# A change to a kernel

A Trainium2 kernel in raw Bass. Each change is traced through the code before it is run; then its result is given, and at the end why.

## The inputs

From the reference program:

~~~python
kernel_name = 'mk_recurrent_d1_jaxref_r4_8e75fa'
~~~

The reference program's inputs, by name, type and shape:

~~~text
L0_attn_x: float32 [8, 1024, 256]
L0_attn_Wq: float32 [256, 256]
L0_attn_Wk: float32 [256, 256]
L0_attn_Wv: float32 [256, 256]
L0_attn_Wo: float32 [256, 256]
L0_attn_rel_emb: float32 [32, 16]
L0_ffn_router_weight: float32 [8, 256]
L0_ffn_gate_up_proj: float32 [8, 512, 256]
L0_ffn_down_proj: float32 [8, 256, 256]
~~~

## The kernel

This version passes the check below. Parts that the changes do not touch are left out, as marked.

~~~python
from contextlib import ExitStack
import concourse.bass as bass
from concourse import mybir
F32 = mybir.dt.float32
BF16 = mybir.dt.bfloat16
I32 = mybir.dt.int32
U32 = mybir.dt.uint32
ALU = mybir.AluOpType
ACT = mybir.ActivationFunctionType
AX = mybir.AxisListType
P = 128
B, S, D = 8, 1024, 256
H, HD = 16, 16
G = 4
NG = H // G
T = S // P
NT = B * T
KD = D // P
E, F = 8, 256
NU = B * NG
EPS = 1e-5
BIG = 1.0e30
LOWEST = -3.0e38
NBUCKET = 32
NREL = 2 * P + P
QCAP = B * S
NX = 2 * B * S // P + E
DUMMY = E * QCAP
NROW = DUMMY + E * P
QTERM = (0, 0, 0, 1, 1, 2)
KTERM = (0, 1, 2, 0, 1, 0)
NTERM = len(QTERM)
KROWS = NTERM * HD
MROWS = 3
def ahead(nc, ctx, prefix, shapes):
    tensors = {name: ctx.enter_context(nc.sbuf_tensor(prefix + name, shape, F32))
               for name, shape in shapes.items()}
    return {"loaded": ctx.enter_context(nc.semaphore(prefix + "loaded")), **tensors}
def phase_a(nc, x, cst, ffn, att, xs, xT_dram, slots_dram, dl_dram, fvec_dram, frow_dram, tab, unused):
    with ExitStack() as ctx:
        def sb(name, shape, dt=F32):
            return ctx.enter_context(nc.sbuf_tensor("a_" + name, shape, dt))
        def sem(name):
            return ctx.enter_context(nc.semaphore("a_" + name))
        ps = ctx.enter_context(nc.psum_tensor("a_ps", [P, 8, 512], F32))
# ... lines 46 to 121 left out
        CST = 16 * 7
        def pairs(eng, body):
            for j in range(2):
                body(0, j, False)
            with eng.Fori(1, B // 2 - 1) as i:
                for j in range(2):
                    body(i, j, False)
            for j in range(2):
                body(B // 2 - 1, j, j == 1)
# ... lines 131 to 137 left out
            def load(blk, j):
                sp.dma_start(xb[:, j], x[bass.ds(blk * S, S), :].rearrange("(t p) d -> p t d", p=P)
                             ).then_inc(x_loaded[j], 16)
            def store(blk, j):
                sp.wait_ge(xT_ready, blk * 4 + 4)
                sp.dma_start(xT_dram[bass.ds(blk, 1)].rearrange("o p k s -> (o p) k s"),
                             xT[:, j]).then_inc(xT_stored[j], 16)
                sp.wait_ge(slot_ready, blk + 1)
                sp.dma_start(slots_dram[bass.ds(blk, 1)].rearrange("o p s -> (o p) s"),
                             slot[:, j]).then_inc(slot_stored[j], 16)
                sp.dma_start(dl_dram[bass.ds(blk, 1)].rearrange("o p s -> (o p) s"),
                             dl[:, j]).then_inc(slot_stored[j], 16)
# ... lines 150 to 156 left out
            def for_later(blk):
                sp.dma_start(ffn["wgu"][:, bass.ds(blk, 1)], cst["wgu"][:, bass.ds(blk, 1)]).then_inc(ffn["loaded"], 16)
                sp.dma_start(ffn["wd"][:, bass.ds(blk, 1)], cst["wd"][:, bass.ds(blk, 1)]).then_inc(ffn["loaded"], 16)
                share = 2 * H // B
                sp.dma_start(frow_dram[bass.ds(blk * share, share)],
                             fvec_dram[bass.ds(blk * share, share), :].unsqueeze(1).to_broadcast([share, P, NREL])
                             ).then_inc(f_stored, 16)
# ... lines 164 to 186 left out
            def scatter(blk, j):
                pool.wait_ge(xn_ready, blk * T + T)
                pool.wait_ge(slot_ready, blk + 1)
                pool.sem_inc(ppassed, 1)
                for c in range(2):
                    for t in range(T):
                        nc.gpsimd.indirect_dma_start(
                            xs[:, :], bass.IndirectOffsetOnAxis(ap=slot[:, j, c * T + t:c * T + t + 1], axis=0),
                            xn[:, j, t, :], None).then_inc(scattered[j], 16)
# ... lines 196 to 208 left out
        def _(act):
            def root(blk):
                act.wait_ge(var_ready, blk + 1)
                nc.scalar.activation(sd[:], var[:], ACT.Sqrt).then_inc(sd_ready, 1)
            root(0)
            def block_(i, j, last):
                blk = i * 2 + j
                if not isinstance(i, int) or i:
                    act.wait_ge(xT_stored[j], i * 16)
                for c in range(4):
                    act.wait_ge(xnT_psum, blk * 4 + c + 1)
                    nc.scalar.copy(xT[:, j, :, c * 256:(c + 1) * 256],
                                   ps[:, c % 2, :].rearrange("p (k s) -> p k s", k=KD)
                                   ).then_inc(xT_ready, 1)
                    if c == 2 and not last:
                        root(blk + 1)
            pairs(act, block_)
        @block.vector
        def _(v):
            n = [0]
            V = nc.vector
            def seq(ins):
                ins.then_inc(dve, 1)
                n[0] += 1
                v.wait_ge(dve, base[0] + n[0])
                return ins
# ... lines 235 to 351 left out
        def _(pe):
            M = nc.tensor
# ... lines 354 to 392 left out
def phase_b(nc, cst, ffn, att, frow_dram, xs, ys, tab):
    U = 4
    with ExitStack() as ctx:
        def sb(name, shape, dt=F32):
            return ctx.enter_context(nc.sbuf_tensor("b_" + name, shape, dt))
        def sem(name):
            return ctx.enter_context(nc.semaphore("b_" + name))
        ps = ctx.enter_context(nc.psum_tensor("b_ps", [P, 8, 512], F32))
# ... lines 401 to 421 left out
        def fixed(t):
            return isinstance(t, int)
        def loop(eng, body):
            for j in range(U):
                body(0, j)
            with eng.Fori(1, NX // U - 1) as i:
                for j in range(U):
                    body(i, j)
            for j in range(U):
                body(NX // U - 1, j)
# ... lines 432 to 434 left out
            def body(i, j):
                t = i * U + j
                if not fixed(t) or t >= U:
                    sp.wait_ge(xT_psum, t - U + 1)
                row = nc.sync.value_load(tab[0:1, 0, bass.ds(t, 1)], min_val=0, max_val=NROW - P)
                sp.dma_start(xt[:, j, :], xs[bass.ds(row, P), :]).then_inc(x_loaded[j], 16)
# ... lines 441 to 456 left out
        def _(pool):
            def body(i, j):
                t = i * U + j
                pool.wait_ge(y_ready, t + 1)
                pool.dma_start(ys[bass.ds(t * P, P), :], y[:, j % 2, :]).then_inc(y_stored[j % 2], 16)
            loop(pool, body)
            for n in range(2):
                pool.wait_ge(y_stored[n], 16 * (NX // 2))
        @block.tensor
        def _(pe):
            M = nc.tensor
            pe.wait_ge(ffn["loaded"], 16 * 2 * E)
            def transpose_x(i, jj):
                t, j = i * U + jj, jj % U
                pe.wait_ge(x_loaded[j], (i + jj // U) * 16 + 16)
                if not fixed(t) or t >= 2:
                    pe.wait_ge(xT_ready, t - 1)
                for k in range(KD):
                    ins = M.transpose(xt_ps[:, j % 2, k * P:(k + 1) * P], xt[:, j, k * P:(k + 1) * P], ident[:])
                ins.then_inc(xT_psum, 1)
            def gate_up(t, j, e):
                pe.wait_ge(xT_ready, t + 1)
                if not fixed(t) or t >= 2:
                    pe.wait_ge(h_ready, t - 1)
                for k in range(KD):
                    ins = M.matmul(gu_ps[:, j % 2, :], xT[:, j % 2, k, :],
                                   wgu[:, bass.ds(e, 1), k, :].rearrange("p o n -> p (o n)"),
                                   start=(k == 0), stop=(k == KD - 1))
                ins.then_inc(gu_psum, 1)
            def transpose_h(t, j):
                pe.wait_ge(h_ready, t + 1)
                if not fixed(t) or t >= 2:
                    pe.wait_ge(hT_ready, t - 1)
                for k in range(KD):
                    ins = M.transpose(ht_ps[:, j % 2, k * P:(k + 1) * P], h[:, j % 2, k * P:(k + 1) * P], ident[:])
                ins.then_inc(hT_psum, 1)
            def down(t, j, e):
                pe.wait_ge(hT_ready, t + 1)
                if not fixed(t) or t >= 2:
                    pe.wait_ge(y_ready, t - 1)
                for k in range(KD):
                    ins = M.matmul(y_ps[:, j % 2, 0:D], hT[:, j % 2, k, :],
                                   wd[:, bass.ds(e, 1), k, :].rearrange("p o n -> p (o n)"),
                                   start=(k == 0), stop=(k == KD - 1))
                ins.then_inc(y_psum, 1)
            def expert(t):
                return nc.tensor.value_load(tab[0:1, 1, bass.ds(t, 1)], min_val=0, max_val=E - 1)
            def body(i, j):
                t = i * U + j
                if not fixed(t) or t < NX - 1:
                    transpose_x(i, j + 1)
                gate_up(t, j, expert(t))
                if not fixed(t) or t >= 1:
                    transpose_h(t - 1, (j - 1) % U)
                if not fixed(t) or t >= 2:
                    down(t - 2, (j - 2) % U, expert(t - 2))
# ... lines 513 to 518 left out
        def _(act):
            def copy_x(t, j):
                act.wait_ge(xT_psum, t + 1)
                if not fixed(t) or t >= 2:
                    act.wait_ge(gu_psum, t - 1)
                nc.scalar.copy(xT[:, j % 2].rearrange("p k s -> p (k s)"),
                               xt_ps[:, j % 2, 0:D]).then_inc(xT_ready, 1)
            def tanh(t, j):
                act.wait_ge(gu_psum, t + 1)
                if not fixed(t) or t >= 2:
                    act.wait_ge(ga_ready, t - 1)
                nc.scalar.activation(th[:, j % 2, :], gu_ps[:, j % 2, 0:F], ACT.Tanh,
                                     scale=0.5).then_inc(th_ready, 1)
            def copy_h(t, j):
                act.wait_ge(hT_psum, t + 1)
                if not fixed(t) or t >= 2:
                    act.wait_ge(y_psum, t - 1)
                nc.scalar.copy(hT[:, j % 2].rearrange("p k s -> p (k s)"),
                               ht_ps[:, j % 2, 0:F]).then_inc(hT_ready, 1)
            def body(i, j):
                t = i * U + j
                if not fixed(t) or t < NX - 1:
                    copy_x(t + 1, (j + 1) % U)
                tanh(t, j)
                if not fixed(t) or t >= 1:
                    copy_h(t - 1, (j - 1) % U)
# ... lines 545 to 548 left out
        def _(v):
            V = nc.vector
            def swiglu(t, j):
                v.wait_ge(th_ready, t + 1)
                V.scalar_tensor_tensor(out=ga[:, j % 2, :], in0=th[:, j % 2, :], scalar=1.0,
                                       in1=gu_ps[:, j % 2, 0:F], op0=ALU.add, op1=ALU.mult).then_inc(ga_ready, 1)
                v.wait_ge(ga_ready, t + 1)
                if not fixed(t) or t >= 2:
                    v.wait_ge(hT_psum, t - 1)
                V.tensor_tensor(h[:, j % 2, :], gu_ps[:, j % 2, F:2 * F], ga[:, j % 2, :],
                                ALU.mult).then_inc(h_ready, 1)
            def copy_y(i, jj):
                t, j = i * U + jj, jj % U
                v.wait_ge(y_psum, t + 1)
                if not fixed(t) or t >= 2:
                    v.wait_ge(y_stored[j % 2], (i * (U // 2) + jj // 2) * 16)
                V.tensor_copy(y[:, j % 2, :], y_ps[:, j % 2, 0:D]).then_inc(y_ready, 1)
            def body(i, j):
                t = i * U + j
                swiglu(t, j)
                if not fixed(t) or t >= 2:
                    copy_y(i, j - 2)
# ... lines 571 to 573 left out
def phase_c(nc, att, xT_dram, part_dram, ctx_dram, slots_dram, dl_dram, unused, ys, gate_dram):
    with ExitStack() as ctx:
        def sb(name, shape, dt=F32):
            return ctx.enter_context(nc.sbuf_tensor("c_" + name, shape, dt))
        def sem(name):
            return ctx.enter_context(nc.semaphore("c_" + name))
        ps = ctx.enter_context(nc.psum_tensor("c_ps", [P, 8, 512], F32))
        NS = 3
        st_ps = [ps[:, n, :] for n in range(NS)]
        o_ps = ps[:, 3:5].rearrange("p b n -> p (b n)")
        NR = 3
        ring = [ps[:, 5 + n, :] for n in range(NR)]
        PS = 2 * G
        ident, wqkv, cos, sin = att["ident"], att["wqkv"], att["cos"], att["sin"]
        tables = att["bias"][:].rearrange("p (h c) r -> p h c r", c=2)
        bias, biasT = tables[:, :, 0], tables[:, :, 1]
        xT = sb("xT", [P, KD, S])
        qst = sb("qst", [P, NG, G, S], BF16)
        kst = sb("kst", [P, NG, G, S], BF16)
        vst = sb("vst", [P, NG, T, G, 2 * HD])
        qkf = sb("qkf", [P, T, 2 * G * HD])
        ra = sb("ra", [P, T // 2, 2 * G * HD])
        rb = sb("rb", [P, T // 2, 2 * G * HD])
        qk = qkf
        part = [sb(f"part{n}", [P, S], BF16) for n in range(3)]
        rest = sb("rest", [P, S])
        mp = sb("mp", [P, G * T, 3])
        mx = sb("mx", [P, G * T])
        mpart = [sb(f"mpart{n}", [G * T, P], BF16) for n in range(3)]
        mr = sb("mr", [G * T, P])
        prob = sb("prob", [P, PS, S])
        oT = sb("oT", [P, S])
        rs = sb("rs", [P, T * G])
        cn = sb("cn", [P, 2, T, G * HD])
        TU = NT // NU
        slot = sb("slot", [P, B, 2 * T], U32)
        yf = sb("yf", [P, B, 2 * T])
        yg = sb("yg", [P, B, 2 * T])
        dl = sb("dl", [P, B, T])
        ex = sb("ex", [P, B, T])
        w1 = sb("w1", [P, B, T])
        w2 = sb("w2", [P, B, T])
        yrow = sb("yrow", [P, NU, 2, TU])
        yw = sb("yw", [P, NU, 2, TU])
        row_now = sb("row_now", [P, 2, TU], U32)
        w_now = sb("w_now", [P, 2, TU])
        y = sb("y", [P, 2, TU, D])
        z = sb("z", [P, TU, D])
        kones = sem("kones")
        vones = sem("vones")
        mp_set = sem("mp_set")
        passed = sem("passed")
        x_loaded = sem("x_loaded")
        ring_full = sem("ring_full")
        qkf_ready = sem("qkf_ready")
        v_ready = sem("v_ready")
        rope_step = sem("rope_step")
        qk_ready = sem("qk_ready")
        p0_ready = sem("p0_ready")
        flat_ready = sem("flat_ready")
        rest_ready = sem("rest_ready")
        p1_ready = sem("p1_ready")
        p2_ready = sem("p2_ready")
        part_stored = sem("part_stored")
        stack_loaded = [sem(f"stack_loaded{n}") for n in range(2)]
        max_done = sem("max_done")
        mx_ready = sem("mx_ready")
        mr_ready = sem("mr_ready")
        m_ready = sem("m_ready")
        m_loaded = sem("m_loaded")
        st_full = sem("st_full")
        biased = sem("biased")
        exped = sem("exped")
        pv_done = sem("pv_done")
        oT_ready = sem("oT_ready")
        o_ready = sem("o_ready")
        rs_ready = sem("rs_ready")
        cn_ready = sem("cn_ready")
        cn_stored = [sem(f"cn_stored{n}") for n in range(2)]
        NW = 3 + 2 * H
        tab_loaded = sem("tab_loaded")
        w_step = sem("w_step")
        y_step = sem("y_step")
        yrow_ready = sem("yrow_ready")
        now_ready = sem("now_ready")
        y_loaded = sem("y_loaded")
        z_step = sem("z_step")
        z_ready = sem("z_ready")
        th_ready = sem("th_ready")
        g_ready = sem("g_ready")
        g_stored = sem("g_stored")
        NSTACK = 6
        def max_items():
            out = []
            for qt in range(T):
                last = (qt + 1) * P
                near = min(last, 512)
                per = 512 // near
                for h0 in range(0, G, per):
                    out.append(("near", qt, h0, per, last - near, near))
                far = last - near
                if far:
                    per = 512 // far if far <= 256 else 1
                    for h0 in range(0, G, per):
                        out.append(("far", qt, h0, per, 0, far))
            return out
        MAXI = max_items()
        NMAX = len(MAXI)
        PROJ = [("proj", p) for p in range(T // 2)]
        QKT = [("qkT", c) for c in range(2)]
        PIECES = [(kt, h, c, min(S - kt * P, c + 512))
                  for kt in range(T) for h in range(G) for c in range(0, S - kt * P, 512)]
        NP = len(PIECES)
        UPTO = [sum(1 for p in PIECES if p[0] <= kt) for kt in range(T)]
        assert NP % NS == 0
        PV = [(kt, max(kt * P, c), c + 512) for kt in range(T) for c in (0, 512) if kt * P < c + 512]
        NPV = len(PV)
        PV_UPTO = [sum(1 for p in PV if p[0] <= kt) for kt in range(T)]
        OWN = []
        for kt in range(T):
            for h in range(G):
                OWN += [("piece", q, p) for q, p in enumerate(PIECES) if p[:2] == (kt, h)]
                if kt and h in (1, 2):
                    OWN += [("pv", *p) for p in [p for p in PV if p[0] == kt - 1][h - 1:h]]
        MAX_AT = (0, 0, 0, 0, 0, 2, 3, 3, 5, 7, 9, 10, 12, 13, 14, 15, 19, 19, 21, 23, 24, 24, 27, 29,
                  31, 32, 32, 34, 37, 38, 39, 39, 44, 44, 46, 48, 50, 51)
        QKT_AT = (9, 13)
        PROJ_AT = (19, 29, 44, 50)
        MT_AT = 55
        P1_AT = 18
        END_AT = (2, 5, 6)
        GATE_AT = 50
        START = -3
        assert len(MAX_AT) == NMAX
        def plan(u):
            fixed = isinstance(u, int)
            todo = []
            if not fixed or -1 <= u < NU - 1:
                todo += [*zip(MAX_AT, MAXI), (MT_AT, ("mT",))]
            if not fixed or -2 <= u < NU - 2:
                todo += [*zip(QKT_AT, QKT)]
            if not fixed or u < NU - 3:
                todo += [*zip(PROJ_AT, PROJ)]
            if fixed and u < 0:
                late = [("ring", it) for _, it in todo if it not in QKT + PROJ]
                early = [("ring", it) for _, it in todo if it in QKT + PROJ]
                split = [("p1", c) for c in range(2)] if u > START else []
                return early + split + late
            out = []
            for n in range(len(OWN) + 1):
                here = [("ring", it) for at, it in todo if at == n]
                if n == 0 and (not fixed or u >= 1):
                    ring_here = len(here)
                    for at, step in reversed([*zip(END_AT, ("last", "back", "norm"))]):
                        here.insert(min(at, ring_here), (step,))
                out += here
                if n == P1_AT and any(it in QKT for _, it in todo):
                    out += [("p1", 0), ("p1", 1)]
                out += [("step", *st) for st in OWN[n:n + 1]]
            return [st[1:] if st[0] == "step" else st for st in out]
        plans = {u: plan(u) for u in [*range(START, 1), 1, NU - 3, NU - 2, NU - 1]}
        def plan_of(u):
            return plans[u if isinstance(u, int) and u in plans else 1]
        def ring_of(u):
            return [st[1] for st in plan_of(u) if st[0] == "ring"]
        NI = len(ring_of(1))
        assert NI % NR == 0 and all(len(ring_of(u)) == NI for u in (-1, 0, 1))
        NFILL = sum(len(ring_of(u)) for u in range(START, -1))
        def ring_no(u, r):
            if isinstance(u, int) and u < -1:
                return sum(len(ring_of(w)) for w in range(START, u)) + r
            short = NI - len(ring_of(NU - 3)) if isinstance(u, int) and u == NU - 2 else 0
            return u * NI + (NI + NFILL - short + r)
        def bank_no(u, r):
            return ring_no(u if isinstance(u, int) else 1, r) % NR
        def run(eng, body):
            for u in range(START, NG):
                body(u, u // NG, u % NG)
            with eng.Fori(1, B - 1) as i:
                for j in range(NG):
                    body(i * NG + j, i, j)
            for j in range(NG):
                body(NU - NG + j, B - 1, j)
        def steps(u):
            r = 0
            for st in plan_of(u):
                if st[0] == "ring":
                    st = (*st, r)
                    r += 1
                yield st
        def later(u, n):
            return not isinstance(u, int) or u >= n
        block = ctx.enter_context(nc.Block())
        @block.sync
        def _(sp):
            def load_x(b):
                if later(b, 1):
                    sp.wait_ge(v_ready, b * NG * (T // 2))
                sp.dma_start(xT[:], xT_dram[bass.ds(b, 1)].rearrange("o p k s -> (o p) k s")
                             ).then_inc(x_loaded, 16)
            def load_stacks(u, j):
                for n, ready in enumerate((p0_ready, p1_ready, p2_ready)):
                    sp.wait_ge(ready, u * 2 + 2)
                    sp.dma_start(part_dram[n], part[n][:]).then_inc(part_stored, 16)
                sp.wait_ge(part_stored, u * 48 + 48)
                half = G * HD * S
                for stack, terms, at in ((qst, QTERM, 0), (kst, KTERM, half)):
                    t = 0
                    while t < NTERM:
                        step = terms[t + 1] - terms[t] if t + 1 < NTERM else 0
                        n = 1
                        while step >= 0 and t + n < NTERM and terms[t + n] - terms[t + n - 1] == step:
                            n += 1
                        src = bass.AP(tensor=part_dram.tensor, offset=terms[t] * 2 * half + at,
                                      ap=[[step * 2 * half, n], [G * S, HD], [1, G * S]])
                        sp.dma_start(stack[t * HD:(t + n) * HD, j % NG].rearrange("p h s -> p (h s)"),
                                     src).then_inc(stack_loaded[j % 2], 16)
                        t += n
            def load_m(u, j):
                sp.wait_ge(m_ready, u * 3 + 3)
                for n in range(3):
                    sp.dma_start(qst[KROWS + n:KROWS + n + 1, j % NG, :, :].rearrange("o h (q i) -> o (h q) i", i=P),
                                 mpart[n][:]).then_inc(m_loaded, 16)
            def store(u, j, b):
                sp.wait_ge(cn_ready, u + 1)
                sp.dma_start(ctx_dram[bass.ds(b * S, S), j * G * HD:(j + 1) * G * HD]
                             .rearrange("(t p) d -> p t d", p=P), cn[:, j % 2]).then_inc(cn_stored[j % 2], 16)
            load_x(0)
            sp.dma_start(slot[:], slots_dram.rearrange("b p s -> p b s")).then_inc(tab_loaded, 16)
            sp.dma_start(dl[:], dl_dram.rearrange("b p s -> p b s")).then_inc(tab_loaded, 16)
            def body(u, i, j):
                items = ring_of(u)
                if later(u, 1):
                    store(u - 1, (j - 1) % NG, i if j else i - 1)
                if QKT[0] in items:
                    if later(u, -1):
                        sp.wait_ge(stack_loaded[(j + 1) % 2], (i * 2 + (j + 1) // 2 + 1) * 16 * NSTACK)
                    load_stacks(u + 2, (j + 2) % NG)
                if later(u, 0):
                    store_gate(u)
                if MAXI[0] in items:
                    load_m(u + 1, (j + 1) % NG)
                if j == 0 and not (isinstance(i, int) and i == B - 1):
                    load_x(i + 1)
            def store_gate(u):
                sp.wait_ge(g_ready, u + 1)
                sp.dma_start(gate_dram[bass.ds(u * TU * P, TU * P), :].rearrange("(t p) d -> p t d", p=P),
                             z[:]).then_inc(g_stored, 16)
            run(sp, body)
            sp.wait_ge(g_stored, 16 * NU)
            store(NU - 1, NG - 1, B - 1)
            for n in range(2):
                sp.wait_ge(cn_stored[n], 16 * (NU // 2))
        @block.tensor
        def _(pe):
            M = nc.tensor
            def take(u, r):
                k = 0
                if r >= NR:
                    it = ring_of(u)[r - NR]
                elif isinstance(u, int) and u == START:
                    return
                else:
                    prev = ring_of(u - 1) if isinstance(u, int) else ring_of(1)
                    it, k = prev[len(prev) - NR + r], -1
                if it[0] == "proj":
                    pe.wait_ge(v_ready, (u + (3 + k)) * (T // 2) + (it[1] + 1))
                elif it[0] == "qkT":
                    pe.wait_ge(flat_ready, (u + (2 + k)) * 2 + (it[1] + 1))
                elif it[0] == "mT":
                    pe.wait_ge(mr_ready, (u + (1 + k)) + 1)
                else:
                    pe.wait_ge(max_done, (u + (1 + k)) * NMAX + (MAXI.index(it) + 1))
            def proj(i, j, p, bank):
                if p == 0 and j % NG == 0:
                    pe.wait_ge(x_loaded, (i + j // NG) * 16 + 16)
                for t in range(2):
                    for k in range(KD):
                        ins = M.matmul(bank[:, t * 256:t * 256 + 3 * G * HD],
                                       xT[:, k, (2 * p + t) * P:(2 * p + t + 1) * P],
                                       wqkv[:, k, j % NG, :], start=(k == 0), stop=(k == KD - 1))
                ins.then_inc(ring_full, 1)
            def qkT(u, c, bank):
                pe.wait_ge(qk_ready, u * 2 + c + 1)
                for t in range(4):
                    ins = M.transpose(bank[:, t * P:(t + 1) * P], qk[:, 4 * c + t, :], ident[:])
                ins.then_inc(ring_full, 1)
            def maxi(u, i, j, it, bank):
                if it == MAXI[0]:
                    pe.wait_ge(stack_loaded[j % 2], (i * 2 + (j // 2 + 1)) * (16 * NSTACK))
                kind, qt, h0, per, k0, keys = it
                for h in range(h0, h0 + per):
                    c = (h - h0) * keys
                    ins = M.matmul(bank[:, c:c + keys], qst[0:KROWS, j % NG, h, qt * P:(qt + 1) * P],
                                   kst[0:KROWS, j % NG, h, k0:k0 + keys], start=True, stop=True)
                ins.then_inc(ring_full, 1)
            def mT(u, bank):
                pe.wait_ge(mx_ready, u + 1)
                M.transpose(bank[0:G * T, 0:P], mx[:], ident[:]).then_inc(ring_full, 1)
            def piece(u, j, q, kt, h, c, e):
                if isinstance(u, int) and u == 0 and q == 0:
                    pe.wait_ge(kones, 1)
                    pe.wait_ge(vones, 2)
                if q == 0:
                    pe.wait_ge(m_loaded, u * 48 + 48)
                if later(u, 1) or q >= NS:
                    pe.wait_ge(exped, u * NP + q - NS + 1)
                M.matmul(st_ps[q % NS][:, 0:e - c], kst[0:KROWS + MROWS, j, h, kt * P:(kt + 1) * P],
                         qst[0:KROWS + MROWS, j, h, kt * P + c:kt * P + e],
                         start=True, stop=True).then_inc(st_full, 1)
            def pv(u, g, kt, c0, c1):
                pe.wait_ge(exped, u * NP + UPTO[kt])
                if kt == 0 and c0 == 0 and later(u, 1):
                    pe.wait_ge(cn_ready, u)
                for h in range(G):
                    ins = M.matmul(o_ps[32 * h:32 * h + 32, c0:c1], vst[:, g, kt, h, :],
                                   prob[:, (kt * G + h) % PS, c0 - kt * P:c1 - kt * P],
                                   start=(kt == 0), stop=(kt == (3 if c1 == 512 else T - 1)))
                ins.then_inc(pv_done, 1)
            def back(u):
                pe.wait_ge(oT_ready, u + 1)
                for t in range(T):
                    ins = M.transpose(o_ps[:, t * P:(t + 1) * P], oT[:, t * P:(t + 1) * P], ident[:])
                ins.then_inc(o_ready, 1)
            def body(u, i, j):
                for st in steps(u):
                    if st[0] == "piece":
                        piece(u, j, st[1], *st[2])
                    elif st[0] == "pv":
                        pv(u, j, *st[1:])
                    elif st[0] == "last":
                        pv(u - 1, (j - 1) % NG, *PV[-1])
                    elif st[0] == "back":
                        back(u - 1)
                    elif st[0] == "ring":
                        it, r = st[1:]
                        bank = ring[bank_no(u, r)]
                        take(u, r)
                        if it[0] == "proj":
                            proj(i, j + 3, it[1], bank)
                        elif it[0] == "qkT":
                            qkT(u + 2, it[1], bank)
                        elif it[0] == "mT":
                            mT(u + 1, bank)
                        else:
                            maxi(u + 1, i, j + 1, it, bank)
            pe.wait_ge(att["loaded"], 16 * NW)
            run(pe, body)
            pv(NU - 1, NG - 1, *PV[-1])
            back(NU - 1)
        @block.vector
        def _(v):
            V = nc.vector
            V.memset(mp[:], LOWEST).then_inc(mp_set, 1)
            v.wait_ge(mp_set, 1)
            V.memset(kst[KROWS:KROWS + MROWS].rearrange("p a h s -> p (a h s)"), 1.0).then_inc(kones, 1)
            v.wait_ge(tab_loaded, 32)
            V.tensor_copy(yf[:], slot[:]).then_inc(y_step, 1)
            v.wait_ge(y_step, 1)
            for e in range(1, E):
                V.tensor_scalar(yg[:], slot[:], float(e * QCAP), None, ALU.is_ge).then_inc(y_step, 1)
                v.wait_ge(y_step, 2 * e)
                V.scalar_tensor_tensor(out=yf[:], in0=yg[:], scalar=unused[:, e - 1:e], in1=yf[:],
                                       op0=ALU.mult, op1=ALU.subtract, reverse1=True).then_inc(y_step, 1)
                v.wait_ge(y_step, 2 * e + 1)
            for c in range(2):
                V.tensor_copy(yrow[:, :, c, :].rearrange("p (b j) t -> p b j t", b=B),
                              yf[:, :, c * T:(c + 1) * T].rearrange("p b (j t) -> p b j t", t=TU)
                              ).then_inc(yrow_ready, 1)
            v.wait_ge(w_step, 1)
            V.tensor_scalar(w2[:], ex[:], 1.0, None, ALU.add).then_inc(w_step, 1)
            v.wait_ge(w_step, 2)
            V.reciprocal(w2[:], w2[:]).then_inc(w_step, 1)
            v.wait_ge(w_step, 3)
            V.tensor_scalar(w1[:], w2[:], 0.5, None, ALU.mult).then_inc(w_step, 1)
            v.wait_ge(w_step, 4)
            V.tensor_tensor(w2[:], w1[:], ex[:], ALU.mult).then_inc(w_step, 1)
            v.wait_ge(w_step, 5)
            for c, w in enumerate((w1, w2)):
                V.tensor_copy(yw[:, :, c, :].rearrange("p (b j) t -> p b j t", b=B),
                              w[:].rearrange("p b (j t) -> p b j t", t=TU)).then_inc(yrow_ready, 1)
            v.wait_ge(att["loaded"], 16 * NW)
            def maxi(u, j, it, bank):
                kind, qt, h0, per, k0, keys = it
                bank = bank[:, 0:per * keys].rearrange("p (h k) -> p h k", h=per)
                out = mp[:].rearrange("p (h q) n -> p h q n", h=G)[:, h0:h0 + per, qt, :]
                if kind == "near":
                    wn = min(2 * P, keys)
                    if keys > wn:
                        V.tensor_reduce(out[:, :, 1], bank[:, :, 0:keys - wn], AX.X, ALU.max)
                    else:
                        v.sem_inc(passed, 1)
                    for h in range(per):
                        ins = V.tensor_tensor_reduce(
                            out=bank[:, h, keys - wn:keys], in0=bank[:, h, keys - wn:keys],
                            in1=biasT[:, (j % NG) * G + h0 + h, 2 * P - wn:2 * P],
                            scale=1.0, scalar=LOWEST, op0=ALU.add, op1=ALU.max,
                            accum_out=out[:, h, 0:1])
                else:
                    ins = V.tensor_reduce(out[:, :, 2], bank, AX.X, ALU.max)
                ins.then_inc(max_done, 1)
                if it == MAXI[-1]:
                    v.wait_ge(max_done, u * NMAX + NMAX)
                    V.tensor_reduce(mx[:], mp[:], AX.X, ALU.max).then_inc(mx_ready, 1)
            def mT(u, bank):
                if later(u, 1):
                    v.wait_ge(m_loaded, u * 48)
                src = bank[0:G * T, 0:P]
                V.tensor_scalar(mpart[0][:], src, -1.0, None, ALU.mult).then_inc(m_ready, 1)
                v.wait_ge(m_ready, u * 3 + 1)
                V.scalar_tensor_tensor(out=mr[:], in0=src, scalar=-1.0, in1=mpart[0][:], op0=ALU.mult,
                                       op1=ALU.subtract).then_inc(mr_ready, 1)
                v.wait_ge(mr_ready, u + 1)
                V.tensor_copy(mpart[1][:], mr[:]).then_inc(m_ready, 1)
                v.wait_ge(m_ready, u * 3 + 2)
                V.tensor_tensor(mpart[2][:], mr[:], mpart[1][:], ALU.subtract).then_inc(m_ready, 1)
            def add_bias(u, j, q, kt, h):
                v.wait_ge(st_full, u * NP + q + 1)
                w = min(2 * P, S - kt * P)
                V.tensor_tensor(st_ps[q % NS][:, 0:w], st_ps[q % NS][:, 0:w],
                                bias[:, j * G + h, 0:w], ALU.add).then_inc(biased, 1)
            def norm(u, i, jj):
                j = jj % NG
                v.wait_ge(o_ready, u + 1)
                heads = o_ps.rearrange("p (h z) -> p h z", z=2 * HD)
                V.reciprocal(rs[:], heads[:, :, HD]).then_inc(rs_ready, 1)
                v.wait_ge(rs_ready, u + 1)
                if later(u, 2):
                    v.wait_ge(cn_stored[j % 2], (i * 2 + jj // 2) * 16)
                V.tensor_tensor(cn[:, j % 2].rearrange("p t (h z) -> p (t h) z", z=HD), heads[:, :, 0:HD],
                                rs[:].unsqueeze(2).to_broadcast([P, T * G, HD]), ALU.mult).then_inc(cn_ready, 1)
            def body(u, i, j):
                for st in steps(u):
                    if st[0] == "piece" and st[2][2] == 0:
                        add_bias(u, j, st[1], *st[2][:2])
                    elif st[0] == "norm":
                        norm(u - 1, i, j - 1)
                    elif st[0] == "ring" and st[1][0] not in ("proj", "qkT"):
                        it, r = st[1:]
                        v.wait_ge(ring_full, ring_no(u, r) + 1)
                        if it[0] == "mT":
                            mT(u + 1, ring[bank_no(u, r)])
                        else:
                            maxi(u + 1, j + 1, it, ring[bank_no(u, r)])
            run(v, body)
            norm(NU - 1, B - 1, NG - 1)
        @block.scalar
        def _(act):
            def proj(u, j, p, bank):
                src = bank.rearrange("p (t c) -> p t c", t=2)
                w = 2 * G * HD
                at = slice(2 * p, 2 * p + 2)
                nc.scalar.copy(qkf[:, at, :], src[:, :, 0:w]).then_inc(qkf_ready, 1)
                nc.scalar.copy(vst[:, j % NG, at, :, 0:HD],
                               src[:, :, w:w + G * HD].rearrange("p t (h z) -> p t h z", z=HD)).then_inc(v_ready, 1)
            def qkT(u, c, bank):
                at = slice(c * 512, (c + 1) * 512)
                if later(u, 1) and c == 0:
                    act.wait_ge(part_stored, u * 48)
                nc.scalar.copy(part[0][:, at], bank).then_inc(p0_ready, 1)
                nc.scalar.copy(rest[:, at], bank).then_inc(flat_ready, 1)
            def second(u, c):
                act.wait_ge(rest_ready, u * 2 + c + 1)
                nc.scalar.copy(part[1][:, c * 512:(c + 1) * 512],
                               rest[:, c * 512:(c + 1) * 512]).then_inc(p1_ready, 1)
            def piece(u, q, kt, h, c, e):
                if h == 0 and c == 0 and (later(u, 1) or kt >= 2):
                    act.wait_ge(pv_done, u * NPV + (PV_UPTO[kt - 2] if kt >= 2 else kt - 1))
                if c == 0:
                    act.wait_ge(biased, u * (T * G) + (kt * G + h + 1))
                else:
                    act.wait_ge(st_full, u * NP + q + 1)
                nc.scalar.activation(prob[:, (kt * G + h) % PS, c:e], st_ps[q % NS][:, 0:e - c],
                                     ACT.Exp).then_inc(exped, 1)
            def tanh(u):
                act.wait_ge(z_ready, u + 1)
                nc.scalar.activation(y[:, 0], z[:], ACT.Tanh, scale=0.5).then_inc(th_ready, 1)
            def copy_o(u):
                act.wait_ge(pv_done, u * NPV + NPV)
                nc.scalar.copy(oT[:], o_ps).then_inc(oT_ready, 1)
            def body(u, i, j):
                for n, st in enumerate(steps(u)):
                    if n == GATE_AT and later(u, 0):
                        tanh(u)
                    if st[0] == "piece":
                        piece(u, st[1], *st[2])
                    elif st[0] == "last":
                        copy_o(u - 1)
                    elif st[0] == "p1":
                        second(u + 2, st[1])
                    elif st[0] == "ring" and st[1][0] in ("proj", "qkT"):
                        it, r = st[1:]
                        act.wait_ge(ring_full, ring_no(u, r) + 1)
                        if it[0] == "proj":
                            proj(u + 3, j + 3, it[1], ring[bank_no(u, r)])
                        else:
                            qkT(u + 2, it[1], ring[bank_no(u, r)])
            act.wait_ge(tab_loaded, 32)
            nc.scalar.activation(ex[:], dl[:], ACT.Exp).then_inc(w_step, 1)
            run(act, body)
            copy_o(NU - 1)
        @block.gpsimd
        def _(pool):
            nc.gpsimd.memset(vst[:, :, :, :, HD + 1:2 * HD], 0.0).then_inc(vones, 1)
            nc.gpsimd.memset(vst[:, :, :, :, HD:HD + 1], 1.0).then_inc(vones, 1)
            pool.wait_ge(att["loaded"], 16 * NW)
            def rope(u):
                wh = G * HD // 2
                def halves(a):
                    return a.rearrange("p t (a z) -> p t a z", a=2)
                for c in range(2):
                    at = slice(4 * c, 4 * c + 4)
                    pool.wait_ge(qkf_ready, u * 4 + (2 * c + 2))
                    if later(u, 1) or c:
                        pool.wait_ge(qk_ready, u * 2 + c)
                    nc.gpsimd.tensor_tensor(ra[:], qkf[:, at, :], cos[:, at, :], ALU.mult).then_inc(rope_step, 1)
                    for o in range(2):
                        to, of = slice(o * wh, (o + 1) * wh), slice((1 - o) * wh, (2 - o) * wh)
                        nc.gpsimd.tensor_tensor(halves(rb[:])[:, :, :, to], halves(qkf[:, at, :])[:, :, :, of],
                                                halves(sin[:, at, :])[:, :, :, to], ALU.mult).then_inc(rope_step, 1)
                    pool.wait_ge(rope_step, u * 6 + (3 * c + 3))
                    nc.gpsimd.tensor_tensor(qk[:, at, :], ra[:], rb[:], ALU.add).then_inc(qk_ready, 1)
            def split(u):
                for c in range(2):
                    at = slice(c * 512, (c + 1) * 512)
                    pool.wait_ge(flat_ready, u * 2 + (c + 1))
                    nc.gpsimd.tensor_tensor(rest[:, at], rest[:, at], part[0][:, at],
                                            ALU.subtract).then_inc(rest_ready, 1)
                for c in range(2):
                    at = slice(c * 512, (c + 1) * 512)
                    pool.wait_ge(p1_ready, u * 2 + (c + 1))
                    nc.gpsimd.tensor_tensor(part[2][:, at], rest[:, at], part[1][:, at],
                                            ALU.subtract).then_inc(p2_ready, 1)
            def gather(u):
                if later(u, 1):
                    pool.wait_ge(g_ready, u)
                nc.gpsimd.tensor_copy(row_now[:], yrow[:, bass.ds(u, 1)].rearrange("p o c t -> p (o c) t")
                                      ).then_inc(now_ready, 1)
                nc.gpsimd.tensor_copy(w_now[:], yw[:, bass.ds(u, 1)].rearrange("p o c t -> p (o c) t")
                                      ).then_inc(now_ready, 1)
                pool.wait_ge(now_ready, u * 2 + 2)
                pool.sem_inc(passed, 1)
                for c in range(2):
                    for t in range(TU):
                        nc.gpsimd.indirect_dma_start(
                            y[:, c, t, :], None, ys[:, :],
                            bass.IndirectOffsetOnAxis(ap=row_now[:, c, t:t + 1], axis=0)
                        ).then_inc(y_loaded, 16)
            def gate(u, half):
                if half == 0:
                    pool.wait_ge(y_loaded, u * (16 * 2 * TU) + 16 * 2 * TU)
                    nc.gpsimd.tensor_tensor(y[:].rearrange("p c t d -> p (c t) d"), y[:].rearrange("p c t d -> p (c t) d"),
                                            w_now[:].rearrange("p c t -> p (c t)").unsqueeze(2)
                                            .to_broadcast([P, 2 * TU, D]), ALU.mult).then_inc(z_step, 1)
                    pool.wait_ge(z_step, u * 2 + 1)
                    if later(u, 1):
                        pool.wait_ge(g_stored, u * 16)
                    nc.gpsimd.tensor_tensor(z[:], y[:, 0], y[:, 1], ALU.add).then_inc(z_ready, 1)
                else:
                    pool.wait_ge(th_ready, u + 1)
                    nc.gpsimd.tensor_tensor(y[:, 1], y[:, 0], z[:], ALU.mult).then_inc(z_step, 1)
                    pool.wait_ge(z_step, u * 2 + 2)
                    nc.gpsimd.tensor_tensor(z[:], z[:], y[:, 1], ALU.add).then_inc(g_ready, 1)
            def body(u):
                gather(u)
                if not (isinstance(u, int) and u + 2 >= NU):
                    split(u + 2)
                gate(u, 0)
                gate(u, 1)
                if not (isinstance(u, int) and u + 3 >= NU):
                    rope(u + 3)
            rope(0)
            for u in range(2):
                split(u)
                rope(u + 1)
            pool.wait_ge(yrow_ready, 4)
            body(0)
            with pool.Fori(1, NU - 3) as u:
                body(u)
            for u in range(NU - 3, NU):
                body(u)
def phase_d(nc, x, cst, ident, ctx_dram, gate_dram, out):
    with ExitStack() as ctx:
        def sb(name, shape, dt=F32):
            return ctx.enter_context(nc.sbuf_tensor("d_" + name, shape, dt))
        def sem(name):
            return ctx.enter_context(nc.semaphore("d_" + name))
        ps = ctx.enter_context(nc.psum_tensor("d_ps", [P, 4, 512], F32))
        wo = sb("wo", [P, KD, D])
        cx = sb("cx", [P, 2, T, D])
        xr = sb("xr", [P, 2, T, D])
        g2 = sb("g2", [P, 2, T, D])
        cT = sb("cT", [P, 2, D])
        fd = sb("fd", [P, 2, D])
        ob = sb("ob", [P, 2, T, D])
        cst_loaded = sem("cst_loaded")
        c_loaded = [sem(f"c_loaded{n}") for n in range(2)]
        cT_psum = sem("cT_psum")
        cT_ready = sem("cT_ready")
        s_psum = sem("s_psum")
        fd_ready = sem("fd_ready")
        o_ready = sem("o_ready")
        o_stored = [sem(f"o_stored{n}") for n in range(2)]
        block = ctx.enter_context(nc.Block())
        def later(i, n):
            return not isinstance(i, int) or i >= n
        def tiles(eng, body):
            for j in range(2):
                for t in range(T):
                    body(0, j, t)
            with eng.Fori(1, B // 2 - 1) as i:
                for j in range(2):
                    for t in range(T):
                        body(i, j, t)
            for j in range(2):
                for t in range(T):
                    body(B // 2 - 1, j, t)
# ... lines 1191 to 1193 left out
            def load(b, j):
                rows = bass.ds(b * S, S)
                for dst, src in ((cx, ctx_dram), (g2, gate_dram), (xr, x)):
                    sp.dma_start(dst[:, j], src[rows, :].rearrange("(t p) d -> p t d", p=P)).then_inc(c_loaded[j], 16)
            def store(b, j):
                sp.wait_ge(o_ready, b * T + T)
                sp.dma_start(out[bass.ds(b * S, S), :].rearrange("(t p) d -> p t d", p=P),
                             ob[:, j]).then_inc(o_stored[j], 16)
# ... lines 1202 to 1212 left out
        def _(pe):
            M = nc.tensor
            pe.wait_ge(cst_loaded, 16)
            def transpose(i, j, t):
                n = (i * 2 + j) * T + t
                if t == 0:
                    pe.wait_ge(c_loaded[j % 2], i * 48 + (48 if j < 2 else 96))
                if later(i, 1) or j or t >= 2:
                    pe.wait_ge(cT_ready, n - 1)
                for k in range(KD):
                    ins = M.transpose(ps[:, t % 2, k * P:(k + 1) * P], cx[:, j % 2, t, k * P:(k + 1) * P], ident[:])
                ins.then_inc(cT_psum, 1)
            def project(i, j, t):
                n = (i * 2 + j) * T + t
                pe.wait_ge(cT_ready, n + 1)
                if later(i, 1) or j or t >= 2:
                    pe.wait_ge(fd_ready, n - 1)
                for k in range(KD):
                    ins = M.matmul(ps[:, 2 + t % 2, 0:D], cT[:, t % 2, k * P:(k + 1) * P], wo[:, k, :],
                                   start=(k == 0), stop=(k == KD - 1))
                ins.then_inc(s_psum, 1)
            def body(i, j, t):
                if not (isinstance(i, int) and i == B // 2 - 1 and j == 1 and t == T - 1):
                    transpose(i, *((j, t + 1) if t < T - 1 else (j + 1, 0)))
                project(i, j, t)
# ... lines 1238 to 1240 left out
        def _(act):
            def body(i, j, t):
                n = (i * 2 + j) * T + t
                act.wait_ge(cT_psum, n + 1)
                if later(i, 1) or j or t >= 2:
                    act.wait_ge(s_psum, n - 1)
                nc.scalar.copy(cT[:, t % 2, :], ps[:, t % 2, 0:D]).then_inc(cT_ready, 1)
            tiles(act, body)
        @block.vector
        def _(v):
            V = nc.vector
            def body(i, j, t):
                n = (i * 2 + j) * T + t
                if t == 0:
                    v.wait_ge(c_loaded[j], i * 48 + 48)
                v.wait_ge(s_psum, n + 1)
                if later(i, 1) or j or t >= 2:
                    v.wait_ge(o_ready, n - 1)
                V.tensor_tensor(fd[:, t % 2, :], ps[:, 2 + t % 2, 0:D], g2[:, j, t, :],
                                ALU.mult).then_inc(fd_ready, 1)
                v.wait_ge(fd_ready, n + 1)
                if t == 0 and later(i, 1):
                    v.wait_ge(o_stored[j], i * 16)
                V.scalar_tensor_tensor(out=ob[:, j, t, :], in0=fd[:, t % 2, :], scalar=0.5,
                                       in1=xr[:, j, t, :], op0=ALU.mult, op1=ALU.add).then_inc(o_ready, 1)
            tiles(v, body)
def build(nc, x, cst, out):
    xs = nc.dram_tensor("queue_x", [NROW, D], F32, kind="Internal").ap()
    ys = nc.dram_tensor("tiles_y", [NX * P, D], F32, kind="Internal").ap()
    xT_dram = nc.dram_tensor("xT", [B, P, KD, S], F32, kind="Internal").ap()
    slots_dram = nc.dram_tensor("slots", [B, P, 2 * T], U32, kind="Internal").ap()
    dl_dram = nc.dram_tensor("logit_diff", [B, P, T], F32, kind="Internal").ap()
    fvec_dram = nc.dram_tensor("bias_by_distance", [2 * H, NREL], F32, kind="Internal").ap()
    frow_dram = nc.dram_tensor("bias_rows", [2 * H, P, NREL], F32, kind="Internal").ap()
    part_dram = nc.dram_tensor("parts", [3, P, S], BF16, kind="Internal").ap()
    gate_dram = nc.dram_tensor("gate", [B * S, D], F32, kind="Internal").ap()
    ctx_dram = nc.dram_tensor("context", [B * S, D], F32, kind="Internal").ap()
    with ExitStack() as ctx:
        tab = ctx.enter_context(nc.sbuf_tensor("tile_table", [1, 2, NX], I32))
        unused = ctx.enter_context(nc.sbuf_tensor("unused", [P, E], F32))
# ... lines 1281 to 1304 left out
    def rope_table(t):
        q = np.repeat(t * scale, G, axis=1)
        k = np.repeat(t, G, axis=1)
        return np.ascontiguousarray(np.concatenate([q, k], 1).reshape(T, P, 2 * G * HD).transpose(1, 0, 2)).astype(f32)
# ... lines 1309 to 1331 left out
def kernel(L0_attn_x, L0_attn_Wq, L0_attn_Wk, L0_attn_Wv, L0_attn_Wo, L0_attn_rel_emb,
# ... lines 1333 to 1336 left out
    def rows(w):
        return np.ascontiguousarray(np.asarray(w).reshape(KD, P, -1).transpose(1, 0, 2))
# ... lines 1339 to 1355 left out
    aps = {n: nc.dram_tensor("in_" + n, a.shape, mybir.dt.from_np(a.dtype), kind="ExternalInput").ap()
           for n, a in data.items()}
    out = nc.dram_tensor("out", [B * S, D], F32, kind="ExternalOutput").ap()
# ... lines 1359 to 1362 left out
~~~

## The check

Each version is built for the chip and then run in the instruction-level simulator with its race detector on. The run must end, and the outputs must be finite and agree with the reference within bounds. A version can fail by a data race, a semaphore race, a deadlock, NaN or inf, wrong values, a read of memory that it has not written, or a refusal by the build. The simulator fills memory that was never written with NaN and refuses most reads of bytes that still belong to an earlier tile. The race detector takes semaphore waits and drains, with what follows from them, as order. Queue order serves between TensorE's matmuls and transposes, except in the row-tile case below; on another engine it does not order a compute instruction's write after an earlier compute instruction's read, whatever the distance. It also counts as data races, when nothing orders them, two engines on one PSUM bank and 32-partition quadrant, reads included; two matmuls from different row tiles of one tiling mode into one bank and quadrant; and two Pool instructions in which different Q7 cores both read or both write the same 16 partitions, the cores being counted from each operand's start partition. A wait on an engine's compute instruction covers its earlier compute instructions. Most reads of SBUF or PSUM bytes last written under another tensor's name are refused, padding included.

## Change 1, to the kernel above

~~~diff
--- before.py
+++ after.py
@@ -702,7 +702,7 @@
         MT_AT = 55
         P1_AT = 18
         END_AT = (2, 5, 6)
-        GATE_AT = 50
+        GATE_AT = 35
         START = -3
         assert len(MAX_AT) == NMAX
         def plan(u):
@@ -809,12 +809,12 @@
                     if later(u, -1):
                         sp.wait_ge(stack_loaded[(j + 1) % 2], (i * 2 + (j + 1) // 2 + 1) * 16 * NSTACK)
                     load_stacks(u + 2, (j + 2) % NG)
-                if later(u, 0):
-                    store_gate(u)
                 if MAXI[0] in items:
                     load_m(u + 1, (j + 1) % NG)
                 if j == 0 and not (isinstance(i, int) and i == B - 1):
                     load_x(i + 1)
+                if later(u, 0):
+                    store_gate(u)
             def store_gate(u):
                 sp.wait_ge(g_ready, u + 1)
                 sp.dma_start(gate_dram[bass.ds(u * TU * P, TU * P), :].rearrange("(t p) d -> p t d", p=P),
~~~

### Trace

1. The diff.
 - Hunk 1: `GATE_AT` goes from 50 to 35. It is the step index in the scalar engine's `body` at which `tanh(u)` is issued (reads `z`, writes `y[:, 0]`, waits `z_ready`, increments `th_ready`).
 - Hunk 2: in the sync engine's `body`, `store_gate(u)` moves from before `load_m` and `load_x` to after both. It touches `z`, `gate_dram`, `g_ready` and `g_stored`.

2. What does index 35 mean? `for n, st in enumerate(steps(u))` counts every step of the plan, not only the OWN ones. In `plan`, for OWN position n, the order is: ring items with `at == n`, then the two `p1` steps if `n == P1_AT` (18), then `OWN[n]`.

3. Is index 35 always reached? Pieces: kt 0 to 3 give 2 per head and kt 4 to 7 give 1, so NP = 4*(8+4) = 48. The `pv` steps in OWN: kt 1 to 4 give 2 each and kt 5 to 7 give 1 each, 11 in all. OWN has 59 entries, so even u = NU-1, with no ring items, passes 35. `tanh` is issued once per u >= 0, and the count of `th_ready` stays right.

4. Where do the `p1` steps fall for u = 0? MAX_AT entries up to 18 are 0,0,0,0,0,2,3,3,5,7,9,10,12,13,14,15: 16 items. QKT_AT adds 9 and 13: 18 ring items. PROJ_AT starts at 19. There are no END steps, since `u >= 1` fails. OWN[0..17] adds 18. So `("p1", 0)` is index 36 and `("p1", 1)` is 37. For a middle u the three END steps shift them to 39 and 40. With 50, `tanh(u)` came after both; with 35 it comes before both.

5. Does `tanh(0)` need something that follows `p1`? It runs `act.wait_ge(z_ready, u + 1)`, i.e. `z_ready` >= 1. The only increment is on pool, in `gate(u, 0)`: `nc.gpsimd.tensor_tensor(z[:], y[:, 0], y[:, 1], ALU.add).then_inc(z_ready, 1)`. Pool's `body(0)` runs `gather(0)`, then `split(2)` because 0 + 2 < NU, then `gate(0, 0)`.

6. What does `split(2)` wait for? First `flat_ready` >= 5 and 6: scalar's `qkT(2, c)` in its `body(0)`, at OWN positions 9 and 13, ahead of index 35; these are met. Then `pool.wait_ge(p1_ready, u * 2 + (c + 1))`, i.e. 5, then 6.

7. Can `p1_ready` reach 5 earlier? Only `second` increments it. At u = -3, `split` in the plan is empty; u = -2 runs `second(0, 0..1)` and u = -1 runs `second(1, 0..1)`. That totals 4. The fifth increment is `second(2, 0)`, scalar step 36 of u = 0, behind the wait of `tanh(0)` in the same scalar stream. An engine's instruction stream does not pass its own wait; the Trainium skill's PSUM page calls the ScalarE and GpSimd queues strict FIFO.

8. The cycle closes: scalar at `z_ready` >= 1 waits for pool's `gate(0, 0)`; pool is in `split(2)` at `p1_ready` >= 5; that increment sits after the scalar wait. No other engine increments either semaphore. No schedule avoids it, and it happens at the first u that issues `tanh`.

9. Does the second hunk add a cycle? `load_m(u+1)` waits `m_ready`, from vector work on u+1. `load_x(i + 1)` at j = 0 waits `v_ready` >= (i+1)*16, met by the `proj(u+3)` copies in scalar's `body(u)`. Neither needs `g_stored` of u: only `gate(u+1, 0)` does, through `pool.wait_ge(g_stored, u * 16)`, with the previous store issued in the previous sync body. So delaying the store costs time only.

10. Is `z` still protected? The store follows `g_ready` >= u + 1, and the next write of `z` waits for `g_stored`. Bytes and ordering are unchanged; the `load_x` and `load_m` buffers are disjoint from `z`.

11. Forecast. The reordered store is harmless by `g_ready` and `g_stored`. The moved `tanh` puts a wait for pool ahead of the `second` copies that pool needs before it can reach `gate`. Before that point nothing changes in what is read or written, so no race or wrong value is met first. A hang in phase c at u = 0 is expected on every schedule.

Verdict before the run: it deadlocks (chance of passing: 2 in 100).

### Result

The version deadlocked.

~~~text
DeadlockException: Deadlock detected!
simulate(): machine quiescent with 62 timeline(s) still parked — deadlock:
  core 0 I-10747: parked on SemWait { wait: SyncWait { sync_type: semaphore, id: 190, ant_name: Some("c_z_ready"), wait_mode: sem_ge_imm, wait_value: Some(1), wait_reg: None }, receive_overhead_ns: 8 }
  core 0 I-12884: parked on SemWait { wait: SyncWait { sync_type: semaphore, id: 163, ant_name: Some("c_p1_ready"), wait_mode: sem_ge_imm, wait_value: Some(5), wait_reg: None }, receive_overhead_ns: 35 }
[cut]
~~~

## Trying a fix

Steps 4 to 8 of the trace found this fault. I-10747, parked on `c_z_ready` >= 1, is the wait of `tanh(0)`; I-12884, on `c_p1_ready` >= 5, is pool's `split(2)`. The other 60 parked timelines are cut. `tanh` must follow both `p1` steps, at latest index 40.

~~~diff
--- before.py
+++ after.py
@@ -703,5 +703,5 @@
         P1_AT = 18
         END_AT = (2, 5, 6)
-        GATE_AT = 35
+        GATE_AT = 41
         START = -3
         assert len(MAX_AT) == NMAX
~~~

Index 41 is the first that follows both `p1` steps in every plan: 36 and 37 at u = 0, 39 and 40 with the END steps. Pool can then finish `split(u + 2)` and raise `z_ready`. `tanh` still moves ahead of 50, and the moved store stays. The remaining risk is a cycle through the later `store_gate`; but `gate(u + 1, 0)` needs only work of body u, so none is expected. Chance of passing: 94 in 100.

The patched version passed the check.

The run confirms that `GATE_AT = 41` ends the deadlock and that the check passes with the later `store_gate`; no run tested that hunk alone, and no chip ran the patched version. The patch cures the fault, giving up positions 35 to 40. The forecast's "`gate(u + 1, 0)` needs only work of body u" is false: Pool first runs `split(u + 3)`, which needs `second(u + 3, c)` of scalar body u + 1.

## Why change 1 failed

The deciding rule comes from the code and the skill: each engine issues its own stream in order, and the skill calls the ScalarE and GpSimd queues strict FIFO. A wait must therefore not stand ahead of an increment that leads to its own release. Before the change, index 50 put `tanh(u)` behind both p1 steps in every plan that has them. A chip would hang too, since the semaphore cycle lies in the program; not run there.

The trace in hindsight. The forecast of a deadlock was right. Step 7 decided it, with the positions from step 4 and the `flat_ready` counts from step 6; these recount, as do the 48 pieces, 11 pv steps and 59 OWN entries of step 3. None rested on left-out lines. Step 9's judgement that the moved `store_gate(u)` adds no cycle is borne out for the check: the patched version leaves that order alone, and it passed. Its "only `gate(u+1, 0)` does" is too narrow: the closing `sp.wait_ge(g_stored, 16 * NU)` counts that store too, but it stands behind every `store_gate` in the sync stream and adds no cycle.

To carry over. When an issue position on one engine is moved and it carries a semaphore wait, check what kind of step the index counts, then follow the awaited increment through the other engine's stream for any wait that needs work later in the first engine's own stream.
